# A change to a kernel

A Trainium2 kernel in raw Bass. Each change is traced through the code before it is run; then its result is given, and at the end why.

## The inputs

From the reference program:

~~~python
kernel_name = 'mk_metaformer_d1_conv_nchw128_r4_4e395d'
_drawn_inputs = setup_inputs
def setup_inputs(seed: int=0):
    np.random.seed(seed)
    _w = jnp.asarray
    def _rec_inputs():
        import jax
        import jax.numpy as jnp
        _gk = jax.random.key(seed)
        x = -7.109e-05 + 0.9999 * jax.random.normal(jax.random.fold_in(_gk, 1), (8, 32, 64, 64), jnp.float32)
        return x
    x = _rec_inputs()
    def _L0_conv_setup():
        import jax, jax.numpy as jnp
        import numpy as np
        HEADS = 4
        WS = 8
        EPS = 1e-06
        key = jax.random.key(seed)
        k1, k2, k3 = jax.random.split(key, 3)
        B, C, H, W = (8, 32, 64, 64)
        x = jax.random.normal(k1, (B, C, H, W), dtype=jnp.float32)
        norm_w = jnp.ones((C,), dtype=jnp.float32)
        norm_b = jnp.zeros((C,), dtype=jnp.float32)
        qkv_w = jax.random.normal(k2, (3 * C, C), dtype=jnp.float32) * C ** (-0.5)
        qkv_b = jnp.zeros((3 * C,), dtype=jnp.float32)
        proj_w = jax.random.normal(k3, (C, C), dtype=jnp.float32) * C ** (-0.5)
        proj_b = jnp.zeros((C,), dtype=jnp.float32)
        return {'x': x, 'norm_w': norm_w, 'norm_b': norm_b, 'qkv_w': qkv_w, 'qkv_b': qkv_b, 'proj_w': proj_w, 'proj_b': proj_b}
    _L0_conv_all = _L0_conv_setup()
    _L0_conv_in = {k: v for k, v in _L0_conv_all.items() if k in ('norm_w', 'norm_b', 'qkv_w', 'qkv_b', 'proj_w', 'proj_b')}
    del _L0_conv_all
    def _L0_ffn_setup():
        import jax, jax.numpy as jnp
        import numpy as np
        B, N, D, C, E, K = (8, 2048, 32, 32, 8, 2)
        key = jax.random.key(seed)
        k0, k1, k2 = jax.random.split(key, 3)
        x = jax.random.normal(k0, (B, N, D), dtype=jnp.float32)
        router_w = jax.random.normal(k1, (D, E), dtype=jnp.float32) * 0.05
        router_b = jnp.zeros((E,), dtype=jnp.float32)
        expert_w = jax.random.normal(k2, (E, D, C), dtype=jnp.float32) * (1.0 / np.sqrt(D))
        expert_b = jnp.zeros((E, C), dtype=jnp.float32)
        return {'x': x, 'router_w': router_w, 'router_b': router_b, 'expert_w': expert_w, 'expert_b': expert_b}
    _L0_ffn_all = _L0_ffn_setup()
    _L0_ffn_in = {k: v for k, v in _L0_ffn_all.items() if k in ('router_w', 'router_b', 'expert_w', 'expert_b')}
    del _L0_ffn_all
    return {'x': x, 'L0_conv_norm_w': _L0_conv_in['norm_w'], 'L0_conv_norm_b': _L0_conv_in['norm_b'], 'L0_conv_qkv_w': _L0_conv_in['qkv_w'], 'L0_conv_qkv_b': _L0_conv_in['qkv_b'], 'L0_conv_proj_w': _L0_conv_in['proj_w'], 'L0_conv_proj_b': _L0_conv_in['proj_b'], 'L0_ffn_router_w': _L0_ffn_in['router_w'], 'L0_ffn_router_b': _L0_ffn_in['router_b'], 'L0_ffn_expert_w': _L0_ffn_in['expert_w'], 'L0_ffn_expert_b': _L0_ffn_in['expert_b']}
def setup_inputs(seed=0):
    import zlib
    import numpy as np
    out = dict(_drawn_inputs(seed))
    spreads = {'L0_conv_norm_w': (1.0, 0.2),
     'L0_conv_norm_b': (0.0, 0.1),
     'L0_conv_qkv_b': (0.0, 0.1),
     'L0_conv_proj_b': (0.0, 0.1),
     'L0_ffn_router_b': (0.0, 0.1),
     'L0_ffn_expert_b': (0.0, 0.1)}
    factors = {}
    for name, (base, spread) in spreads.items():
        noise = np.random.default_rng([zlib.crc32(name.encode()), seed]).standard_normal(out[name].shape)
        drawn = base * np.exp(spread * noise) if base else spread * noise
        out[name] = jnp.asarray(drawn.astype(out[name].dtype))
    for name, factor in factors.items():
        out[name] = (out[name] * factor).astype(out[name].dtype)
    return out
~~~

## The kernel

This version passes the check below. Parts that the changes do not touch are left out, as marked.

~~~python
from contextlib import ExitStack
import concourse.bass as bass
from concourse import mybir
B, C, H, W = 8, 32, 64, 64
HEADS, WS, E = 4, 8, 8
D = C // HEADS
TOK = WS * WS
NW = W // WS
P = 128
IMG = P // C
GROUPS = B // IMG
CHUNK = WS * W
BANDS = H // WS
CHUNKS = GROUPS * BANDS
QUAD = 4
QUADS = CHUNKS // QUAD
PAIRS = IMG // 2
HALVES = HEADS // 2
SPLITS = 3
SCALE = float(D) ** -0.5
# ... lines 21 to 31 stand in the diff
ALU = mybir.AluOpType
ACT = mybir.ActivationFunctionType
AX = mybir.AxisListType
def metaformer_block(nc, io):
    x_v = io["x"].rearrange("(g b) c y x -> g (b c) (y x)", b=IMG)
    out_v = io["out"].rearrange("(g b) c (n y) x -> (b c) g n (y x)", b=IMG, y=WS)
    with ExitStack() as ctx:
        def sb(name, shape, dt=F32):
            return ctx.enter_context(nc.sbuf_tensor(name, shape, dt))
        def sem(name):
            return ctx.enter_context(nc.semaphore(name))
        stage = sb("stage", [P, CHUNKS * CHUNK])
# ... lines 44 to 56 stand in the diff
        squares = sb("squares", [P, QUAD, CHUNK])
        probs = sb("probs", [P, 4, CHUNK])
        scaled = [(shifted if k < IMG else probs)[:, k % IMG, :] for k in range(2 * IMG)]
        std = sb("std", [P, PIECE])
        rstd = sb("rstd", [P, PIECE])
        rstd_first = sb("rstd_first", [P, QUADS, PIECE])
        stats = sb("stats", [P, CHUNKS, 6])
# ... lines 64 to 70 left out
        neg_max = sb("neg_max", [P, 4, 2 * PAIRS * HEADS])
        gate_copy = [q_sb, k_sb]
        o_tok = sb("o_tok", [P, 2, 16, 32])
        o_rden = sb("o_rden", [P, 2, 32])
        o_norm = sb("o_norm", [P, 2, 8, 32])
# ... lines 76 to 81 left out
        weights = sb("weights_sb", [P, io["weights"].shape[1]])
        const, at = {}, 0
        for n, dims in WEIGHTS:
            cols = dims[0] * (dims[1] if len(dims) > 1 else 1)
            const[n] = weights[:, at:at + cols]
            if len(dims) > 1:
                const[n] = const[n].rearrange("p (a n) -> p a n", a=dims[0])
            at += cols
            if n == "c_eps":
                first_cols = at
        gate_in = out_sb[:, :, :].rearrange("p u n -> p (u n)")
        gate_sel = sb("gate_sel_sb", [P, 2 * IMG * P], BF16)
        qb_scaled = sb("qb_scaled", [P, 1])
        proj_bias = sb("proj_bias", [P, 1])
# ... lines 96 to 103 stand in the diff
        fold = sb("fold", [P, P])
        last_rows = sb("last_rows", [P, 1])
        psum = ctx.enter_context(nc.psum_tensor("psum", [P, 8, 512], F32))
        bank = [psum[:, i, :] for i in range(8)]
        SHARED, OUT_BANK, TURN_BANKS = 0, 1, (6, 7)
        score_banks = psum[:, 2:6, :]
        x_loaded = [sem(f"x_loaded{q}") for q in range(QUADS)]
        x_start_loaded = sem("x_start_loaded")
        first_loaded = sem("first_loaded")
        weights_loaded = sem("weights_loaded")
        gate_in_loaded = sem("gate_in_loaded")
        filled = sem("filled")
        x_win_ready = sem("x_win_ready")
# ... lines 117 to 119 left out
        ln1, ln2 = norm_sems("ln1"), norm_sems("ln2")
# ... lines 121 to 129 left out
        const_step = sem("const_step")
# ... lines 131 to 140 left out
        score_ps = sem("score_ps")
        max_done = sem("max_done")
# ... lines 143 to 147 left out
        o_recip = sem("o_recip")
        o_normed = sem("o_normed")
        o_back = sem("o_back")
        proj_ps = sem("proj_ps")
        x2_done = sem("x2_done")
        logits_ps = sem("logits_ps")
        gate_step = sem("gate_step")
# ... lines 155 to 161 stand in the diff
        pool_scaled = sem("pool_scaled")
        y_step = sem("y_step")
        summed = sem("summed")
        stored = sem("stored")
# ... lines 166 to 180 stand in the diff
                sp.dma_start(stage[:, q * QUAD * CHUNK + skip:(q + 1) * QUAD * CHUNK],
                             x_v[q // per, :, (q % per) * QUAD * CHUNK + skip:(q % per + 1) * QUAD * CHUNK]
                             ).then_inc(x_loaded[q], 16)
            def move_gates(ats):
                for j, at in enumerate(ats):
# ... lines 186 to 214 stand in the diff
            pool.sem_inc(pool_scaled, PS)
            for t in (mean_flat[:, :], ident_pad[:, :], bias_sel[:, :, :, :].rearrange("p e i c -> p (e i c)")):
                pool.memset(t, 0.0).then_inc(zeroed, 1)
            pool.memset(v_flat, 0.0).then_inc(filled, 1)
            pool.wait_ge(filled, 1)
            for b in range(2):
                pool.memset(v_cols[b * 64:b * 64 + 64, :, :, b, 1, :].rearrange("p u g d -> p (u g) d"),
                            1.0).then_inc(filled, 1)
                pool.wait_ge(filled, 2 + b)
            pool.wait_ge(x_start_loaded, 16)
            for q in range(QUADS):
                pool.wait_ge(x_loaded[q], 16)
                with pool.Fori(q * QUAD, (q + 1) * QUAD) as c:
                    pool.tensor_copy(
                        x_win[:, bass.ds(c * CHUNK, CHUNK)].rearrange("p (win y x) -> p win y x", win=NW, y=WS),
# ... lines 230 to 245 stand in the diff
                                   ALU.mult).then_inc(pool_scaled, 1)
            def store(quad, half, j):
                c = quad * (2 * QUAD) + (half * QUAD + j)
                pool.wait_ge(summed, c + (1 + SUM))
                pool.dma_start(out_v[:, bass.ds(quad, 1), half * QUAD + j, :].rearrange("p a n -> p (a n)"),
                               out_sb[:, j % 2, :]).then_inc(stored, 16)
# ... lines 252 to 263 stand in the diff
                        scale(i * 2 + u, j, 0)
                        if j >= 1:
                            store(i, u, j - 1)
                        scale(i * 2 + u, j, 1)
                        if j >= 1:
# ... lines 269 to 276 stand in the diff
            return slice(0, CHUNK) if half is None else slice(half * CHUNK // 2, (half + 1) * CHUNK // 2)
        def centre(pe, sems, quad, j, source, half=None, banks=(0, 1)):
            c = quad * QUAD + j
            if half != 1:
                pe.wait_ge(sems["squared"], c + (1 + XC - len(banks)))
            one = nc.tensor.matmul(bank[banks[j % len(banks)]][:, cols(half)], const["c_centre"][:, :], source(c, half),
                                   start=True, stop=True)
            if half != 0:
                one.then_inc(sems["centred_ps"], 1)
        def variances(pe, sems, quad, at=2, pieces=range(PIECES)):
            if pieces[0] == 0:
                pe.wait_ge(sems["std_ready"], quad + ONE)
                pe.wait_ge(sems["squared"], quad * QUAD + (QUAD + XC))
            for r in pieces:
                for j in range(QUAD):
                    last = nc.tensor.matmul(bank[at][32 * j:32 * j + 32, 0:PIECE], mean_pieces[r],
                                            squares[:, j, r * PIECE:r * PIECE + PIECE],
                                            start=(r == 0), stop=(r == PIECES - 1), skip_group_check=True)
            if pieces[-1] == PIECES - 1:
                last.then_inc(sems["var_ps"], 1)
        def spread(pe, sems, quad, js, banks, source, pieces=range(PIECES)):
            if pieces[0] == 0:
                pe.wait_ge(sems["rstd_ready"], quad + (1 + ONE))
                pe.wait_ge(sems["normed"], quad * QUAD + (js[-1] + 1 + NORMED - len(banks)))
# ... lines 301 to 307 left out
        def square(act, sems, quad, j, target, banks=(0, 1)):
            c = quad * QUAD + j
            centred = bank[banks[j % len(banks)]]
            act.wait_ge(sems["centred_ps"], c + 1)
            nc.scalar.activation(target[:, bass.ds(c * CHUNK, CHUNK)], centred[:, :], ACT.Copy)
            if j == 0:
                act.wait_ge(sems["var_ps"], quad + ONE)
            nc.scalar.activation(squares[:, j, :], centred[:, :], ACT.Square).then_inc(sems["squared"], 1)
        def deviations(act, sems, quad, eps, at=2):
            act.wait_ge(sems["var_ps"], quad + (1 + ONE))
            act.wait_ge(sems["rstd_ready"], quad + ONE)
            nc.scalar.activation(std[:, :], bank[at][:, 0:PIECE], ACT.Sqrt, bias=eps).then_inc(sems["std_ready"], 1)
        def reciprocals(dve, sems, quad):
            dve.wait_ge(sems["std_ready"], quad + (1 + ONE))
            dve.wait_ge(sems["rstd_ps"], quad * QUAD + ONE)
            nc.vector.reciprocal(rstd[:, :], std[:, :]).then_inc(sems["rstd_ready"], 1)
        def normalise(dve, sems, quad, j, target, banks):
            c = quad * QUAD + j
            at = bass.ds(c * CHUNK, CHUNK)
            dve.wait_ge(sems["rstd_ps"], c + (1 + ONE))
            nc.vector.tensor_tensor(target[:, at], target[:, at], bank[banks[j % len(banks)]][:, :],
                                    ALU.mult).then_inc(sems["normed"], 1)
# ... lines 330 to 333 left out
        def _(pe):
            for s, k in ((proj_ps, ONE), (ln1["var_ps"], ONE), (ln2["var_ps"], ONE),
                         (ln1["rstd_ps"], ONE), (ln2["rstd_ps"], ONE)):
                pe.sem_inc(s, k)
            pe.sem_inc(y_step, Y)
            pe.sem_inc(turned_ps, TURNED)
# ... lines 340 to 342 left out
            def constants(pe):
                pe.wait_ge(const_step, 2)
                for r in range(PIECES):
                    last = nc.tensor.matmul(bank[3 + r // 4][:, r % 4 * P:r % 4 * P + P],
                                            ident_pad[:, PIECES - r:PIECES - r + P], spread_one[:, :],
                                            start=True, stop=True)
                last.then_inc(spread_ps, 1)
            def fold_experts(pe):
                pe.wait_ge(const_step, 7)
                nc.tensor.matmul(bank[7][:, 2 * C:4 * C], fold[:, :], const["c_we"].rearrange("p a n -> p (a n)"),
                                 start=True, stop=False, skip_group_check=True)
                for eh in range(2):
                    nc.tensor.matmul(bank[7][:, (2 + eh) * C:(3 + eh) * C],
                                     bias_sel[:, eh, :, :].rearrange("p i c -> p (i c)"), const["c_eb"][:, 0, 0:C],
                                     start=False, stop=(eh == 1), skip_group_check=True)
            def spread_first(quad, pieces=range(PIECES)):
                spread(pe, ln1, quad, range(QUAD), LN1_BANKS, rstd_first[:, quad, :], pieces)
            for q in range(2):
# ... lines 361 to 374 stand in the diff
                for j in range(QUAD):
                    centre(pe, ln1, q, j, natural)
                    spread_first(q - 2, range(2 * j, 2 * j + 2))
                variances(pe, ln1, q)
            fold_experts(pe)
            nc.tensor.matmul(bank[7][:, 0:1], const["c_wp"][:, :], const["c_vb"][:, :],
# ... lines 381 to 390 left out
            def values(m):
                pe.wait_ge(k_done, m + 1)
                for w in range(NW):
                    for hl in range(2):
                        last = nc.tensor.matmul(bank[SHARED][64 * hl:64 * hl + 64, w * 64:w * 64 + 64],
                                                x_cur[:, w * TOK:w * TOK + TOK], const["c_wv"][:, hl, :],
                                                start=True, stop=True)
                last.then_inc(v_ps, 1)
            def scores(m, u, hf):
# ... lines 400 to 403 left out
                for pp in range(2):
                    for par in range(2):
                        win = hf * 4 + pp * 2 + par
                        for b in range(IMG):
                            rows = slice(C * b, C * b + C)
                            last = nc.tensor.matmul(score_banks[64 * par:64 * par + 64, b, pp * 256:pp * 256 + 256],
                                                    q_two[rows, u, win * TOK:win * TOK + TOK],
                                                    k_head[rows, u, :, win * TOK:win * TOK + TOK], start=True, stop=True)
                last.then_inc(score_ps, 1)
            def turn(n, v):
# ... lines 414 to 444 stand in the diff
                nc.tensor.matmul(bank[at][:, :], const["c_wp"][:, :], o_chan[:, :],
                                 start=True, stop=True).then_inc(proj_ps, 1)
            def tokens(c, half):
                at = cols(half)
                return act_all[:, bass.ds(c * CHUNK + at.start, at.stop - at.start)]
            def chunk(m, u, first=False, final=False):
                before = (m - 1, 1 - u)
                for hf in range(2):
# ... lines 453 to 465 left out
                    elif hf == 0:
                        pe.wait_ge(x2_done, CHUNKS - 2 + X2)
                        pe.wait_ge(v_done, CHUNKS * 2)
# ... lines 469 to 484 left out
                    if hf == 1 and not first:
                        if final:
                            pe.wait_ge(ln2["std_ready"], 1 + ONE)
# ... lines 488 to 514 left out
            def router(quad, half=None):
                if half != 1:
                    pe.wait_ge(ln2["normed"], quad * QUAD + (QUAD + NORMED))
                    pe.wait_ge(ln2["std_ready"], quad + (1 + ONE))
# ... lines 519 to 521 left out
                    one = nc.tensor.matmul(bank[2][32 * j:32 * j + 32, at], const["c_router"][:, 0, 0:C],
                                           t_norm[:, start + at.start:start + at.stop], start=True, stop=True)
                if half != 0:
                    one.then_inc(logits_ps, 1)
# ... lines 526 to 539 left out
            def experts(quad, j, eh):
# ... lines 541 to 544 left out
                for b in range(IMG):
                    last = nc.tensor.matmul(bank[6 + j % 2][32 * b:32 * b + 32, :], experts_sb[:, eh, :],
                                            scaled[eh * IMG + b], start=(eh == 0), stop=(eh == 1),
                                            skip_group_check=True)
                last.then_inc(y_step, 1)
            def next_norm(quad, at):
                if at < 2 * QUAD:
                    centre(pe, ln2, quad, at // 2, tokens, half=at % 2)
                if at in (8, 9):
                    if at == 8:
                        pe.wait_ge(gate_step, (quad - 1) * GATE_OPS + (1 + ONE))
# ... lines 556 to 576 left out
            pe.wait_ge(x2_done, CHUNKS - 1 + X2)
            for j in range(QUAD):
                centre(pe, ln2, 1, j, tokens)
            pe.wait_ge(gate_step, 1 + ONE)
# ... lines 581 to 584 left out
            pe.wait_ge(x2_done, CHUNKS + X2)
            for q in range(QUADS - 2):
                mixture(q, norm_next=True)
            mixture(QUADS - 2, enter=True)
            mixture(QUADS - 1)
        @block.scalar
        def _(act):
            for sems in (ln1, ln2):
# ... lines 593 to 598 stand in the diff
            act.wait_ge(first_loaded, 16)
            nc.scalar.activation(std[:, 0:3], const["c_eps"][:, :], ACT.Sqrt)
            def first_norm(quad):
                for j in range(QUAD):
                    square(act, ln1, quad, j, act_all)
                deviations(act, ln1, quad, const["c_eps"][:, 0:1])
            first_norm(0)
            first_norm(1)
            with act.Fori(0, QUADS - 2) as q:
# ... lines 608 to 620 left out
            def copy_keys(m):
                act.wait_ge(k_ps, m + 1)
                act.wait_ge(k_masks, m)
                nc.scalar.activation(k_sb[:, :], bank[0][:, :], ACT.Identity,
                                     bias=const["c_kb"][:, 0:1]).then_inc(k_done, 1)
            def mask_keys(m, u, h):
                if h == 0:
                    act.wait_ge(k_done, m + 1)
                one = nc.scalar.activation(k_head[:, u, h, :], k_sb[:, :], ACT.Copy,
                                           scale=const["c_masks"][:, IMG + h:IMG + h + 1])
                if h == HEADS - 1:
                    one.then_inc(k_masks, 1)
# ... lines 633 to 638 left out
            def exps(n, w):
                act.wait_ge(turned_ps, n * NW + (w + 1 + TURNED))
                nc.scalar.activation(probs[:, w % 4, :], bank[TURN_BANKS[w % 2]][:, :], ACT.Exp).then_inc(exp_done, 1)
            def chunk(m, u, first=False, final=False):
                for hf in range(2):
# ... lines 644 to 660 left out
                    if hf == 0:
                        if final:
                            square(act, ln2, 0, 1, t_norm, banks=(SHARED,))
                        else:
                            copy_keys(m + 1)
# ... lines 666 to 678 stand in the diff
            act.wait_ge(x_win_ready, CHUNKS)
            copy_queries(0, 0)
            copy_keys(0)
            for h in range(HEADS):
                mask_keys(0, 0, h)
            act.wait_ge(filled, 3)
            copy_values(0, 0)
            instance_deviation(1)
            chunk(0, 0, first=True)
# ... lines 688 to 697 left out
            def gate_exps(quad):
                act.wait_ge(gate_step, quad * GATE_OPS + (10 + ONE))
                nc.scalar.activation(small[:, 5, :], small[:, 4, :], ACT.Exp).then_inc(gate_exp, 1)
            def gate_logits(quad):
                act.wait_ge(logits_ps, quad + 1)
                nc.scalar.activation(logit, bank[2][:, :], ACT.Identity, bias=const["c_rb"][:, 0:1]
                                     ).then_inc(gate_step, 1)
            def gate_copies(quad, step, first=False):
                act.wait_ge(gate_step, quad * GATE_OPS + (step + ONE))
# ... lines 707 to 712 left out
                    one = nc.scalar.activation(gate_parts[:, 1, :], g_a, ACT.Copy)
                one.then_inc(gate_step, 1)
            def copy_gates(quad, j, i):
                c = quad * QUAD + j
# ... lines 717 to 728 stand in the diff
                        if norm_next and (j, i) == (1, 0):
                            deviations(act, ln2, quad + 2, const["c_eps"][:, 1:2])
                        if gate_next and (j, i) == (1, 0):
# ... lines 732 to 734 left out
                                gate_copies(quad + 1, step)
            gate_logits(0)
            layer_norm(1)
# ... lines 738 to 744 stand in the diff
        @block.vector
        def _(dve):
            for s, k in ((ln1["normed"], NORMED), (ln2["normed"], NORMED), (x2_done, X2),
                         (scaled_done, SC), (summed, SUM), (gate_step, ONE),
                         (ln1["rstd_ready"], ONE), (ln2["rstd_ready"], ONE)):
                dve.sem_inc(s, k)
            def statistics(c):
                dve.wait_ge(ln1["normed"], c + (1 + NORMED))
                nc.vector.bn_stats(stats[:, bass.ds(c, 1), :].rearrange("p a s -> p (a s)"),
                                   act_all[:, bass.ds(c * CHUNK, CHUNK)]).then_inc(stats_done, 1)
# ... lines 755 to 758 left out
            def instance_affine(g):
# ... lines 760 to 762 left out
                nc.vector.tensor_scalar(inst[:, 2, g:g + 1], inst[:, 1, g:g + 1], const["c_nw"][:, 0:1], None,
                                        ALU.mult).then_inc(inst_step, 1)
                dve.wait_ge(inst_step, g * 4 + 3)
                nc.vector.tensor_tensor(inst[:, 3, g:g + 1], moments[:, g, 0:1], inst[:, 2, g:g + 1],
                                        ALU.mult).then_inc(inst_step, 1)
# ... lines 768 to 770 left out
                nc.vector.tensor_scalar(inst_t[:, at], inst[:, 3, g:g + 1].to_broadcast([P, BANDS]),
                                        -1.0, const["c_nb"][:, 0:1], ALU.mult, ALU.add).then_inc(affine_ready, 1)
            def first_norm(quad):
                for j in range(QUAD):
                    normalise(dve, ln1, quad, j, act_all, LN1_BANKS)
            def reciprocals_first(quad):
                dve.wait_ge(ln1["std_ready"], quad + (1 + ONE))
                nc.vector.reciprocal(rstd_first[:, bass.ds(quad, 1), :].rearrange("p a n -> p (a n)"), std[:, :]
                                     ).then_inc(ln1["rstd_ready"], 1)
            def constants():
                dve.wait_ge(zeroed, 3)
                dve.wait_ge(first_loaded, 16)
                nc.vector.tensor_copy(mean_flat[:, :].rearrange("p (r q) -> p r q", r=PIECES)[:, :, 0:C:PIECES],
# ... lines 784 to 790 stand in the diff
                                      const["c_ident"][:, 0:E].rearrange("p (e i) -> p e i", e=2)).then_inc(const_step, 1)
                nc.vector.tensor_tensor(block_ones[:, :], const["c_ident"][:, :], const["c_centre"][:, :],
                                        ALU.subtract).then_inc(const_step, 1)
                nc.vector.tensor_reduce(last_rows[:, :], const["c_ident"][:, C - 1:P:C], AX.X, ALU.add
                                        ).then_inc(const_step, 1)
                dve.wait_ge(const_step, 5)
                nc.vector.tensor_scalar(last_rows[:, :], last_rows[:, :], -float(C), None, ALU.mult
                                        ).then_inc(const_step, 1)
                dve.wait_ge(const_step, 6)
                nc.vector.scalar_tensor_tensor(out=fold[:, :], in0=block_ones[:, :], scalar=last_rows[:, 0:1],
                                               in1=const["c_ident"][:, :], op0=ALU.mult, op1=ALU.add
                                               ).then_inc(const_step, 1)
                dve.wait_ge(spread_ps, 1)
                nc.vector.tensor_copy(spread_pieces[:, :, :].rearrange("p (a r) n -> p a (r n)", a=2),
                                      psum[:, 3:5, :]).then_inc(spread_ready, 1)
# ... lines 806 to 812 left out
            dve.wait_ge(weights_loaded, 16)
# ... lines 814 to 820 left out
            for j in range(QUAD):
                normalise(dve, ln1, QUADS - 1, j, act_all, LN1_BANKS)
                if j >= 1:
                    statistics((QUADS - 1) * QUAD + j - 1)
            dve.wait_ge(bias_ps, 1)
            nc.vector.tensor_tensor(proj_bias[:, :], bank[7][:, 0:1], const["c_pb"][:, :],
                                    ALU.add).then_inc(biases_ready, 1)
            nc.vector.tensor_copy(experts_sb[:, :, :].rearrange("p a n -> p (a n)"), bank[7][:, 2 * C:4 * C]
                                  ).then_inc(experts_ready, 1)
            statistics(CHUNKS - 1)
# ... lines 831 to 845 stand in the diff
                t = o_tok[:, hf, :, :]
                nc.vector.transpose(t.rearrange("p g c -> p (g c)"), bank[OUT_BANK][:, :]).then_inc(o_turned, 1)
# ... lines 848 to 861 stand in the diff
                nc.vector.transpose(o_chan[:, hf * 256:hf * 256 + 256],
                                    o_norm[:, hf, :, :].rearrange("p g c -> p (g c)")).then_inc(o_back, 1)
            def residual(n, bank_at=0):
                dve.wait_ge(proj_ps, n + 1 + ONE)
                at = bass.ds(n * CHUNK, CHUNK)
                nc.vector.scalar_tensor_tensor(out=act_all[:, at], in0=bank[bank_at][:, :], scalar=proj_bias[:, 0:1],
                                               in1=x_win[:, at], op0=ALU.add, op1=ALU.add).then_inc(x2_done, 1)
# ... lines 869 to 883 stand in the diff
                    reciprocals(dve, ln2, 0)
            chunk(0, first=True)
            with dve.Fori(0, CHUNKS // 2 - 1) as i:
                chunk(i * 2 + 1)
                chunk(i * 2 + 2)
            chunk(CHUNKS - 1, final=True)
# ... lines 890 to 895 stand in the diff
            def g(t):
                return t.rearrange("p (g e) -> p g e", e=E)
            v = nc.vector
            rank8 = const["c_rank"][:, :].unsqueeze(1).to_broadcast([P, CHUNK // E, E])
            best, second, best_rank, second_rank, gap, e_gap, total, p_best, p_second = range(9)
            def gates(quad, n):
                dve.wait_ge(gate_step, quad * GATE_OPS + (n + ONE))
# ... lines 903 to 949 left out
            def combine(quad, j):
                c = quad * QUAD + j
                dve.wait_ge(y_step, c * 2 + (2 + Y))
                dve.wait_ge(out_free, c + 1)
                nc.vector.tensor_tensor(
                    out_sb[:, j % 2, :].rearrange("p (y win x) -> p win y x", win=NW, y=WS),
                    bank[6 + j % 2][:, :].rearrange("p (win y x) -> p win y x", win=NW, y=WS),
                    act_all[:, bass.ds(c * CHUNK, CHUNK)].rearrange("p (win y x) -> p win y x", win=NW, y=WS),
                    ALU.add).then_inc(summed, 1)
            def mixture(quad, gate_next=False, norm_next=False):
# ... lines 960 to 968 stand in the diff
                            dve.wait_ge(y_step, c * 2 + (k // IMG + 1))
                        if k % IMG != 0:
                            dve.wait_ge(gate_ps, c * 8 + (k + 1))
                            nc.vector.tensor_tensor(scaled[k], x_rep[:, j // 2, k % IMG, j % 2, :],
                                                    gate_bank(k, not norm_next), ALU.mult).then_inc(scaled_done, 1)
                        if gate_next and n < GATE_OPS and n not in ACT_STEPS:
                            gates(quad + 1, n)
                        if norm_next and n == 10:
                            reciprocals(dve, ln2, quad + 2)
# ... lines 978 to 995 left out
def _layout(i):
# ... lines 997 to 1031 left out
    c = {
# ... lines 1033 to 1035 left out
        "c_eps": np.tile(np.array([EPS_CONV, EPS_FFN, EPS_INST], f), (P, 1)),
# ... lines 1037 to 1042 left out
        "c_router": router.reshape(P, QUAD, P), "c_rb": np.tile(w["ffn_router_b"], P // E).reshape(P, 1),
        "c_rank": np.tile(np.arange(E, 0, -1, dtype=f), (P, 1)),
# ... lines 1045 to 1062 left out
~~~

## The check

Each version is built for the chip and then run in the instruction-level simulator with its race detector on. The run must end, and the outputs must be finite and agree with the reference within bounds. A version can fail by a data race, a semaphore race, a deadlock, NaN or inf, wrong values, a read of memory that it has not written, or a refusal by the build. The simulator fills memory that was never written with NaN and refuses most reads of bytes that still belong to an earlier tile.

## Change 1, to the kernel above

~~~diff
--- before.py
+++ after.py
@@ -21,11 +21,10 @@
 EPS_CONV, EPS_FFN, EPS_INST = 1e-6, 1e-5, 1e-6
 PIECES = 8
 PIECE = CHUNK // PIECES
-WEIGHTS = (("c_centre", (P,)), ("c_mean", (C,)), ("c_spread", (QUAD, P)), ("c_eps", (3,)),
+WEIGHTS = (("c_centre", (P,)), ("c_mean", (C,)), ("c_eps", (3,)), ("c_ident", (P,)), ("c_spread", (QUAD, P)),
            ("c_wq", (P,)), ("c_wk", (P,)), ("c_wv", (2, IMG * C // 2)), ("c_qb", (1,)), ("c_kb", (1,)), ("c_vb", (1,)),
            ("c_wp", (P,)), ("c_pb", (1,)), ("c_nw", (1,)), ("c_nb", (1,)), ("c_masks", (IMG + HEADS,)),
-           ("c_ident", (P,)), ("c_router", (QUAD, P)), ("c_rb", (1,)), ("c_rank", (E,)),
-           ("c_we", (2, C)), ("c_eb", (QUAD, P)))
+           ("c_router", (QUAD, P)), ("c_rb", (1,)), ("c_rank", (E,)), ("c_we", (2, C)), ("c_eb", (QUAD, P)))
 FAR = -3.0e38
 F32 = mybir.dt.float32
 BF16 = mybir.dt.bfloat16
@@ -44,13 +43,13 @@
         x_win = sb("x_win", [P, CHUNKS * CHUNK])
         act_all = sb("act_all", [P, CHUNKS * CHUNK])
         half = 2 * IMG * CHUNK
-        q_two = sb("q_two", [P, 2, CHUNK])
+        q_two = stage[:, 0:2 * CHUNK].rearrange("p (u n) -> p u n", u=2)
         k_head = stage[:, half:2 * half].rearrange("p (u h n) -> p u h n", u=2, h=HEADS)
         x_rep = stage[:, :].rearrange("p (v b j n) -> p v b j n", v=2, b=IMG, j=2)
         t_norm = x_win
         window_work = sb("window_work", [P, 4 * CHUNK])
         shifted = window_work[:, :].rearrange("p (s n) -> p s n", s=4)
-        shifted_unit = window_work[:, :].rearrange("p (u s g k) -> p u (s g) k", u=2, s=2, k=TOK)
+        shifted_unit = window_work[:, :].rearrange("p (u b h k) -> p u b h k", u=2, b=IMG, k=TOK)
         out_sb = sb("out_sb", [P, 2, CHUNK])
         v_cols = sb("v_cols", [P, 2, NW * IMG * HALVES, 2, 2, D])
         v_flat = v_cols[:].rearrange("p u g b n d -> p (u g b n d)")
@@ -96,8 +95,9 @@
         experts_sb = sb("experts_sb", [P, 2, C])
         mean_flat = sb("mean_flat", [P, PIECES * (C + 1)])
         mean_pieces = [mean_flat[:, r * C:r * C + C] for r in range(PIECES)]
-        ident_pad = sb("ident_pad", [P, PIECES + P])
-        spread_one = sb("spread_one", [P, P])
+        ident_pad = sb("ident_pad", [P, PIECES + P], BF16)
+        spread_one = sb("spread_one", [P, P], BF16)
+        ones = sb("ones", [IMG, CHUNK])
         spread_pieces = sb("spread_pieces", [P, PIECES, P])
         bias_sel = sb("bias_sel", [P, 2, IMG, C])
         block_ones = sb("block_ones", [P, P])
@@ -155,7 +155,8 @@
         gate_exp = sem("gate_exp")
         gates_in = [sem(f"gates_in{j}") for j in range(QUAD)]
         x_rep_in = [sem(f"x_rep_in{u}") for u in range(2)]
-        x_rep_pool = sem("x_rep_pool")
+        x_rep_act = [sem(f"x_rep_act{u}") for u in range(2)]
+        last_set = sem("last_set")
         gate_ps = sem("gate_ps")
         scaled_done = sem("scaled_done")
         gate_copied = sem("gate_copied")
@@ -166,15 +167,14 @@
         out_free = sem("out_free")
         XC, NORMED, X2, TURNED, EXP, SC, Y, PS, SUM, OUT, ONE = 2, 4, 3, 2, 2, 2, 2, 2, 2, 2, 1
         GATE_OPS = 25
-        POOL_IMAGES = 1
-        REPEATS = (IMG * IMG * 16, (IMG - POOL_IMAGES) * IMG * 16)
+        REPEATS, ACT_REPEATS = IMG * IMG * 16, IMG // 2 * IMG * 16
         DVE_UNITS = 2 * IMG - 2
         ACT_STEPS = (0, 21, 23)
         block = ctx.enter_context(nc.Block())
         @block.sync
         def _(sp):
             per = BANDS // QUAD
-            start = 2 * CHUNK
+            start = CHUNK
             sp.dma_start(stage[:, 0:start], x_v[0, :, 0:start]).then_inc(x_start_loaded, 16)
             for q in range(QUADS):
                 skip = start if q == 0 else 0
@@ -186,29 +186,40 @@
                     for s in range(SPLITS):
                         sp.dma_start(gate_rows[32 * s:32 * s + 32, bass.ds(at, CHUNK)],
                                      gate_parts[32 * j:32 * j + 32, s, :]).then_inc(gates_in[j], 16)
-            def repeat_tokens(at, pair):
-                for b in range(IMG if pair == 0 else IMG - POOL_IMAGES):
+            def repeat_tokens(at, pair, images=range(IMG // 2)):
+                for b in images:
                     for e in range(IMG):
-                        sp.dma_start(x_rep[32 * e:32 * e + 31, pair, b, :, :].rearrange("p j n -> p (j n)"),
-                                     t_norm[32 * b:32 * b + 31, bass.ds(at, 2 * CHUNK)]).then_inc(x_rep_in[pair], 16)
+                        sp.dma_start(x_rep[32 * e:32 * e + 32, pair, b, :, :].rearrange("p j n -> p (j n)"),
+                                     t_norm[32 * b:32 * b + 32, bass.ds(at, 2 * CHUNK)]).then_inc(x_rep_in[pair], 16)
+            def last_channels(quad):
+                sp.wait_ge(logits_ps, quad + 1)
+                at = quad * (QUAD * CHUNK)
+                sp.dma_start(t_norm[C - 1:P:C, bass.ds(at, QUAD * CHUNK)].rearrange("p (j n) -> p j n", j=QUAD),
+                             ones[:, :].unsqueeze(1).to_broadcast([IMG, QUAD, CHUNK])).then_inc(last_set, 16)
             first = [j * CHUNK for j in range(QUAD)]
-            sp.wait_ge(ln2["normed"], QUAD + NORMED)
             sp.wait_ge(filled, 5)
-            repeat_tokens(first[0], 0)
-            sp.wait_ge(filled, 6)
-            repeat_tokens(first[2], 1)
+            last_channels(0)
+            sp.wait_ge(last_set, 16)
+            repeat_tokens(first[0], 0, range(IMG))
+            repeat_tokens(first[2], 1, range(IMG))
+            last_channels(1)
             sp.wait_ge(gate_step, GATE_OPS + ONE)
             move_gates(first)
-            with sp.Fori(0, QUADS - 1) as q:
+            def quad_ahead(q, after=True):
                 used0, used1 = sp.snap(q * (2 * QUAD) + (4 + Y)), sp.snap(q * (2 * QUAD) + (8 + Y))
                 split = sp.snap(q * GATE_OPS + (2 * GATE_OPS + ONE))
                 ats = [sp.snap(q * (QUAD * CHUNK) + (QUAD + j) * CHUNK) for j in range(QUAD)]
                 sp.wait_ge(y_step, used0)
+                sp.wait_ge(last_set, sp.snap(q * 16 + 32))
                 repeat_tokens(ats[0], 0)
                 sp.wait_ge(gate_step, split)
                 move_gates(ats)
                 sp.wait_ge(y_step, used1)
                 repeat_tokens(ats[2], 1)
+                if after:
+                    last_channels(q + 2)
+            for q in range(QUADS - 1):
+                quad_ahead(q, after=(q + 2 < QUADS))
         @block.gpsimd
         def _(pool):
             pool.sem_inc(out_free, OUT)
@@ -230,16 +241,24 @@
                         stage[:, bass.ds(c * CHUNK, CHUNK)].rearrange("p (y win x) -> p win y x", win=NW, y=WS),
                     ).then_inc(x_win_ready, 1)
             pool.memset(gate_rows[:, :], 0.0).then_inc(filled, 1)
-            pool.wait_ge(x_win_ready, CHUNKS)
-            pool.wait_ge(ln1["centred_ps"], CHUNKS)
-            pool.memset(stage[:, 0:half], 1.0).then_inc(filled, 1)
-            pool.wait_ge(score_ps, 2 * CHUNKS)
-            pool.memset(stage[:, half:2 * half], 1.0).then_inc(filled, 1)
-            pool.wait_ge(filled, 6)
+            pool.memset(ones[:, :], 1.0).then_inc(filled, 1)
+            def divide(n, hf):
+                pool.wait_ge(o_recip, n * 2 + (hf + 1))
+                t = o_tok[:, hf, :, :]
+                for p in range(PAIRS):
+                    last = pool.tensor_tensor(
+                        o_norm[:, hf, :, p * 16:p * 16 + 16].rearrange("p g (b d) -> p g b d", b=2),
+                        t[:, p * 8:p * 8 + 8, :].rearrange("p g (b n d) -> p g b n d", b=2, n=2)[:, :, :, 0, :],
+                        o_rden[:, hf, p * 16:p * 16 + 16].rearrange("p (g b) -> p g b", b=2).unsqueeze(3)
+                        .to_broadcast([P, 8, 2, D]), ALU.mult)
+                last.then_inc(o_normed, 1)
+            with pool.Fori(0, CHUNKS) as n:
+                for hf in range(2):
+                    divide(n, hf)
             def scale(quad, j, i):
                 c = quad * QUAD + j
                 if j % 2 == 0 and i == 0:
-                    pool.wait_ge(x_rep_in[j // 2], quad * REPEATS[j // 2] + REPEATS[j // 2])
+                    pool.wait_ge(x_rep_in[j // 2], quad * (REPEATS - ACT_REPEATS) + REPEATS)
                 pool.wait_ge(gate_copied, c * 2 + (i + 1))
                 pool.wait_ge(y_step, c * 2 + (i + 1))
                 pool.tensor_tensor(scaled[i * IMG], x_rep[:, j // 2, 0, j % 2, :], gate_copy[i][:, :],
@@ -252,12 +271,6 @@
             def left(quad, half, j):
                 pool.wait_ge(stored, quad * (2 * QUAD * 16) + (half * QUAD + j + 1) * 16)
                 pool.sem_inc(out_free, 1)
-            def repeat_tokens(quad, b):
-                at = (quad * QUAD + 2) * CHUNK
-                pool.wait_ge(y_step, quad * (2 * QUAD) + Y)
-                for e in range(IMG):
-                    pool.dma_start(x_rep[32 * e:32 * e + 31, 1, b, :, :].rearrange("p j n -> p (j n)"),
-                                   t_norm[32 * b:32 * b + 31, bass.ds(at, 2 * CHUNK)]).then_inc(x_rep_pool, 16)
             with pool.Fori(0, QUADS // 2) as i:
                 for u in range(2):
                     for j in range(QUAD):
@@ -269,8 +282,6 @@
                             left(i, u, j - 1)
                         if j == 0 and u == 1:
                             left(i, 0, QUAD - 1)
-                        if j < POOL_IMAGES:
-                            repeat_tokens(i * 2 + u, IMG - 1 - j)
                     store(i, u, QUAD - 1)
                 left(i, 1, QUAD - 1)
         def cols(half):
@@ -361,14 +372,13 @@
                 for j in range(QUAD):
                     if q == 0 and j == 0:
                         pe.wait_ge(x_start_loaded, 16)
-                    if j == (2 if q == 0 else 0):
+                    if j == (1 if q == 0 else 0):
                         pe.wait_ge(x_loaded[q], 16)
                     centre(pe, ln1, q, j, natural)
                 if q == 0:
+                    constants(pe)
                     pe.wait_ge(mean_ready, 1)
                 variances(pe, ln1, q)
-                if q == 0:
-                    constants(pe)
             pe.wait_ge(spread_ready, 1)
             for q in range(2, QUADS):
                 pe.wait_ge(x_loaded[q], 16)
@@ -414,31 +424,28 @@
                 if v % 2 == 0:
                     pe.wait_ge(shifted_done, n * 4 + (v // 2 + 1))
                 pe.wait_ge(exp_done, n * NW + (v + 1))
-                unit, pp = v // 2, v % 2
-                for half_b in range(2):
-                    for hh in range(HALVES):
-                        k = half_b * HALVES + hh
-                        at = pp * 256 + hh * P
-                        last = nc.tensor.transpose(bank[TURN_BANKS[v % 2]][:, k * P:k * P + P],
-                                                   shifted[:, unit % 2 * 2 + half_b, at:at + P], const["c_ident"][:, :])
+                unit, hh = v // 2, v % 2
+                for b in range(IMG):
+                    heads = shifted_unit[:, unit % 2, b, HALVES * hh:HALVES * hh + HALVES, :]
+                    last = nc.tensor.transpose(bank[TURN_BANKS[v % 2]][:, b * P:b * P + P],
+                                               heads.rearrange("p h k -> p (h k)"), const["c_ident"][:, :])
                 last.then_inc(turned_ps, 1)
             def weigh(n, u, v):
-                hf, ip, pp = v // 4, v // 2 % 2, v % 2
+                hf, pp, hh = v // 4, v // 2 % 2, v % 2
                 if v == 0:
                     pe.wait_ge(v_done, n * 2 + 2)
                 if v % 4 == 0:
                     pe.wait_ge(o_turned, n * 2 + hf)
                 pe.wait_ge(exp_done, n * NW + (v + 1 + EXP))
                 for par in range(2):
-                    for hh in range(HALVES):
-                        for half_b in range(2):
-                            b, win = ip * 2 + half_b, hf * 4 + pp * 2 + par
-                            at, k = hh * 256 + (win % 4) * TOK, half_b * HALVES + hh
-                            last = nc.tensor.matmul(
-                                bank[OUT_BANK][C * b:C * b + C, at:at + TOK],
-                                v_cols[:, u, (win * IMG + b) * HALVES + hh, :, :, :].rearrange("p b n d -> p (b n d)"),
-                                probs[:, v % 4, k * P + par * TOK:k * P + par * TOK + TOK],
-                                start=True, stop=True)
+                    win = pp * 2 + par
+                    at = hh * 256 + win * TOK
+                    for b in range(IMG):
+                        group = ((hf * 4 + win) * IMG + b) * HALVES + hh
+                        last = nc.tensor.matmul(bank[OUT_BANK][C * b:C * b + C, at:at + TOK],
+                                                v_cols[:, u, group, :, :, :].rearrange("p b n d -> p (b n d)"),
+                                                probs[:, v % 4, b * P + par * TOK:b * P + par * TOK + TOK],
+                                                start=True, stop=True)
                 last.then_inc(pv_ps, 1)
             def project(n, at=SHARED):
                 pe.wait_ge(o_back, n * 2 + 2)
@@ -593,6 +600,8 @@
                 act.sem_inc(sems["squared"], XC)
                 act.sem_inc(sems["std_ready"], ONE)
             act.sem_inc(exp_done, EXP)
+            for u in range(2):
+                act.sem_inc(x_rep_act[u], ONE)
             act.dma_start(weights[:, 0:first_cols], io["weights"][:, 0:first_cols]).then_inc(first_loaded, 16)
             act.dma_start(weights[:, first_cols:], io["weights"][:, first_cols:]).then_inc(weights_loaded, 16)
             act.dma_start(gate_in, io["gate_sel"]).then_inc(gate_in_loaded, 16)
@@ -666,13 +675,16 @@
                     exps(m, 4 * hf)
                     if hf == 0 and final:
                         square(act, ln2, 0, 2, t_norm, banks=(SHARED,))
+                    elif hf == 0:
+                        mask_keys(m + 1, 1 - u, 0)
                     elif not final:
-                        mask_keys(m + 1, 1 - u, 2 * hf)
+                        mask_keys(m + 1, 1 - u, 3)
                     exps(m, 4 * hf + 1)
                     if hf == 0 and final:
                         square(act, ln2, 0, 3, t_norm, banks=(SHARED,))
-                    elif not final:
-                        mask_keys(m + 1, 1 - u, 2 * hf + 1)
+                    elif hf == 0:
+                        mask_keys(m + 1, 1 - u, 1)
+                        mask_keys(m + 1, 1 - u, 2)
             instance_deviation(0)
             act.wait_ge(affine_ready, 1)
             current(0)
@@ -717,12 +729,23 @@
                 act.wait_ge(gate_ps, c * 8 + (i * IMG + 1))
                 act.wait_ge(pool_scaled, c * 2 + (i + 1))
                 nc.scalar.activation(gate_copy[i][:, :], bank[4][:, :], ACT.Copy).then_inc(gate_copied, 1)
+            def repeat_tokens(quad, pair, b):
+                act.wait_ge(y_step, (quad - 1) * 2 * QUAD + (4 * pair + 4 + Y))
+                act.wait_ge(last_set, quad * 16 + 16)
+                at = (quad * QUAD + 2 * pair) * CHUNK
+                for e in range(IMG):
+                    act.dma_start(x_rep[32 * e:32 * e + 32, pair, b, :, :].rearrange("p j n -> p (j n)"),
+                                  t_norm[32 * b:32 * b + 32, at:at + 2 * CHUNK]).then_inc(x_rep_act[pair], 16)
             def mixture(quad, gate_next=False, norm_next=False):
                 if gate_next:
                     gate_logits(quad + 1)
                 for j in range(QUAD):
                     for i in range(2):
                         copy_gates(quad, j, i)
+                        if j == 0 and quad > 0:
+                            repeat_tokens(quad, 1, 2 + i)
+                        if j == 2 and quad + 1 < QUADS:
+                            repeat_tokens(quad + 1, 0, 2 + i)
                         if norm_next and j == 0:
                             square(act, ln2, quad + 2, 2 * i, t_norm)
                             square(act, ln2, quad + 2, 2 * i + 1, t_norm)
@@ -738,7 +761,7 @@
             gate_exps(0)
             for step in (21, 23):
                 gate_copies(0, step, first=True)
-            with act.Fori(0, QUADS - 2) as q:
+            for q in range(QUADS - 2):
                 mixture(q, gate_next=True, norm_next=True)
             mixture(QUADS - 2, gate_next=True)
             mixture(QUADS - 1)
@@ -784,7 +807,7 @@
                                       const["c_mean"][:, 0:C:PIECES].unsqueeze(1).to_broadcast([P, PIECES, IMG])
                                       ).then_inc(mean_ready, 1)
                 nc.vector.tensor_reduce(spread_one[:, :], const["c_spread"].rearrange("p j n -> p n j"),
-                                        AX.X, ALU.add).then_inc(const_step, 1)
+                                        AX.X, ALU.max).then_inc(const_step, 1)
                 dve.wait_ge(weights_loaded, 16)
                 nc.vector.tensor_copy(ident_pad[:, PIECES:PIECES + P], const["c_ident"][:, :]).then_inc(const_step, 1)
                 nc.vector.tensor_copy(bias_sel[:, :, :, C - 1],
@@ -831,15 +854,16 @@
             instance_moments(1)
             dve.wait_ge(gate_in_loaded, 16)
             nc.vector.tensor_copy(gate_sel[:, :], gate_in)
-            def shift(m, hf, ip):
-                unit = hf * 2 + ip
+            def shift(m, hf, pp):
+                unit = hf * 2 + pp
                 dve.wait_ge(score_ps, m * 2 + (hf + 1))
-                t = score_banks[:, 2 * ip:2 * ip + 2, :].rearrange("p b (g k) -> p (b g) k", k=TOK)
-                nc.vector.tensor_reduce(neg_max[:, unit, :], t, AX.X, ALU.max, negate=True).then_inc(max_done, 1)
+                t = score_banks[:, :, pp * 256:pp * 256 + 256].rearrange("p b (h k) -> p b h k", k=TOK)
+                m_t = neg_max[:, unit, :].rearrange("p (b h) -> p b h", h=HEADS)
+                nc.vector.tensor_reduce(m_t, t, AX.X, ALU.max, negate=True).then_inc(max_done, 1)
                 dve.wait_ge(max_done, m * 4 + (unit + 1))
                 dve.wait_ge(turned_ps, m * NW + (2 * unit - 2 + TURNED))
-                nc.vector.tensor_tensor(shifted_unit[:, unit % 2, :, :], t,
-                                        neg_max[:, unit, :].unsqueeze(2).to_broadcast([P, 2 * PAIRS * HEADS, TOK]),
+                nc.vector.tensor_tensor(shifted_unit[:, unit % 2, :, :, :], t,
+                                        m_t.unsqueeze(3).to_broadcast([P, IMG, HEADS, TOK]),
                                         ALU.add).then_inc(shifted_done, 1)
             def divide(n, hf):
                 dve.wait_ge(pv_ps, n * NW + (4 * hf + 4))
@@ -848,14 +872,6 @@
                 dve.wait_ge(o_turned, n * 2 + (hf + 1))
                 nc.vector.reciprocal(o_rden[:, hf, :], t.rearrange("p g (b n d) -> p (g b) n d", b=2, n=2)[:, :, 1, 0]
                                      ).then_inc(o_recip, 1)
-                dve.wait_ge(o_recip, n * 2 + (hf + 1))
-                for p in range(PAIRS):
-                    last = nc.vector.tensor_tensor(
-                        o_norm[:, hf, :, p * 16:p * 16 + 16].rearrange("p g (b d) -> p g b d", b=2),
-                        t[:, p * 8:p * 8 + 8, :].rearrange("p g (b n d) -> p g b n d", b=2, n=2)[:, :, :, 0, :],
-                        o_rden[:, hf, p * 16:p * 16 + 16].rearrange("p (g b) -> p g b", b=2).unsqueeze(3)
-                        .to_broadcast([P, 8, 2, D]), ALU.mult)
-                last.then_inc(o_normed, 1)
             def turn_back(n, hf):
                 dve.wait_ge(o_normed, n * 2 + (hf + 1))
                 dve.wait_ge(proj_ps, n + ONE)
@@ -869,15 +885,15 @@
             def chunk(m, first=False, final=False):
                 for hf in range(2):
                     shift(m, hf, 0)
+                    if not first:
+                        turn_back(m - 1, hf)
                     shift(m, hf, 1)
                     if hf == 0 and first:
                         instance_affine(1)
                     if hf == 0 and not first:
                         divide(m - 1, 1)
-                        turn_back(m - 1, 1)
                     if hf == 1:
                         divide(m, 0)
-                        turn_back(m, 0)
                     if hf == 1 and not first:
                         residual(m - 1)
                 if final:
@@ -890,6 +906,7 @@
             for j in range(QUAD):
                 normalise(dve, ln2, 0, j, t_norm, LN2_FIRST)
             divide(CHUNKS - 1, 1)
+            turn_back(CHUNKS - 1, 0)
             turn_back(CHUNKS - 1, 1)
             def wide(k):
                 return small[:, k, :].unsqueeze(2).to_broadcast([P, CHUNK // E, E])
@@ -960,9 +977,8 @@
                 for j in range(QUAD):
                     c = quad * QUAD + j
                     if j % 2 == 0:
-                        dve.wait_ge(x_rep_in[j // 2], quad * REPEATS[j // 2] + REPEATS[j // 2])
-                    if j == 2:
-                        dve.wait_ge(x_rep_pool, quad * (POOL_IMAGES * IMG * 16) + POOL_IMAGES * IMG * 16)
+                        dve.wait_ge(x_rep_in[j // 2], quad * (REPEATS - ACT_REPEATS) + REPEATS)
+                        dve.wait_ge(x_rep_act[j // 2], quad * ACT_REPEATS + ONE)
                     for k in range(2 * IMG):
                         n = j * 2 * IMG + k
                         if k % IMG == 1:
~~~

### Trace

**Step 1. The hunks in order.**
- WEIGHTS: `c_ident` and `c_spread` both move behind `c_eps`.
- Buffers: `q_two` becomes `stage[:, 0:2 * CHUNK]`. `shifted_unit` is viewed as (u, b, h, k).
- `ident_pad` and `spread_one` become BF16. `ones` is new.
- Semaphores: `x_rep_act` (two) and `last_set` are new, `x_rep_pool` goes. REPEATS becomes 256 and ACT_REPEATS is 128.
- sync: the first load is one chunk. `last_channels` writes rows 31, 63, 95, 127 of `t_norm`. Repeats copy 32 rows, and the quad loop is unrolled.
- gpsimd: the stage memsets go, `ones` is filled, `divide` arrives, and the Pool repeats go.
- tensor: `x_loaded` is awaited at j = 1, `constants(pe)` runs before `variances`, and `turn`/`weigh` are re-indexed.
- scalar: preloads of `x_rep_act`, reordered `mask_keys`, two images repeated by DMA, an unrolled loop.
- vector: `spread_one` reduces with max. `shift` works by window pair. The multiply leaves `divide`, `turn_back` moves later, and the x_rep waits change.

**Step 2. The weight layout.** The loop sets `first_cols = at` when `n == "c_eps"`, and the diff does not touch that line.
- Before: c_centre 128 + c_mean 32 + c_spread 512 + c_eps 3 = 675 columns under `first_loaded`.
- After: 128 + 32 + 3 = 163 columns. `c_ident` occupies 163:291 and `c_spread` occupies 291:803. Both now arrive by the second DMA, `weights[:, first_cols:]`, which signals `weights_loaded`.

Who reads them before that signal? In `constants()` on Vector the order is `wait_ge(zeroed, 3)`, `wait_ge(first_loaded, 16)`, the `mean_flat` copy (columns 128:160, covered), then `tensor_reduce(spread_one[:, :], const["c_spread"]...)`, and only then `dve.wait_ge(weights_loaded, 16)`. The `c_ident` copy into `ident_pad` follows the wait and is covered. The `c_spread` read precedes it.

**Step 3. Does something else order that read?** `zeroed` comes from Pool memsets that wait for no weights. Scalar issues both weight DMAs back to back, with separate semaphores. The Trainium skill's DMA page says that DMAs through the same engine are not ordered, and that only the full completion count of a DMA shows that its data has landed. `first_loaded` at 16 therefore says nothing about columns 291:803.

The call to `constants()` stands in omitted lines. The printed top-level `dve.wait_ge(weights_loaded, 16)` comes after that omitted stretch. `variances(pe, ln1, 0)` needs `mean_ready` from `constants()`, so the call must come before the first norm. No printed line ahead of it waits for the weights. The read and the DMA write of `c_spread` are unordered.

**Step 4. The early PE block.** `constants(pe)` waits `const_step` 2: one increment from the reduce, one from `ident_pad`. Vector reaches both without any variance, so moving the call forward makes no cycle. Both matmul operands are BF16 together. Max into BF16 is not an accumulation. It equals the sum if the four `c_spread` slices are nonnegative with one nonzero per place; the values are left out.

**Step 5. `q_two` over stage chunks 0 and 1.** Do natural reads of `stage` remain? Scalar passes `x_win_ready` at 16 before `copy_queries(0, 0)`, which ends Pool's reads. It has also consumed the `centred_ps` increments of LN1. Closed for both readers.

**Step 6. x_rep over `q_two` and `k_head`.** SP waits `filled` 5: v_flat 1, two column fills 3, gate_rows 4, ones 5. `last_channels(0)` then waits `logits_ps` 1, from router(0), which PE issues after every `scores` call. Matmuls complete in program order, so the stage operands are finished with.

**Step 7. Counts of the repeats.** Quad 0: SP sends 4 images × 4 × 16 = 256 per pair, and the waits ask 0 + 256. Quad 1: SP adds 128, and the waits ask 384. Scalar adds 2 × 4 × 16 = 128 onto the preload 1, and Vector asks 129. Quad 3: 3 × 128 + 256 = 640 and 385, both reached. Pool reads only image 0, which SP carries.
`last_set`: 16 before the first repeats, then 32 for quad 1, 48 for quad 2, 64 for quad 3. Scalar's `quad * 16 + 16` gives the same values.

**Step 8. Reuse of x_rep by Scalar.** For quad 1, pair 0, it waits `y_step` 0 + 4 + 2, so chunks 0 and 1 are done. Pair 1 waits 10, all of quad 0. Those products need gate copies that Scalar has already issued by j = 2 or by the next j = 0. No cycle appears in the printed lines.

**Step 9. Pool `divide`.** Vector runs turn_back(m-1,0), divide(m-1,1), turn_back(m-1,1), divide(m,0). Take m = 1: divide(1,0) rewrites `o_tok[0]` after turn_back(0,0) waited `o_normed` 1, so Pool has finished with it. `o_norm[0]` is rewritten only after o_recip(1,0), behind turn_back(0,0). At the end divide(15,1) comes before turn_back(15,0) and turn_back(15,1), which ask 31 and 32 of 32 increments. GpSimd touches only SBUF here.
Where PE issues project(m-1) relative to scores(m, u, 1) is left out, so the effect of the later turn_back(m-1,1) on that chain cannot be decided.

**Step 10. `turn` and `weigh`.** v = 3: unit 1, hh 1. The transpose input is heads 2:4 of image b from pair pp = 1, going to columns b*128. `weigh` takes hf 0, pp 1, hh 1, windows 2 and 3, and reads b*128 + par*64. The partitions hold (head in pair, key), as in `v_cols`. Consistent. Key masks run 0, 1, 2, then 3, and `k_masks` is still raised at 3.

**Step 11. Forecast.** The first fault is the `c_spread` read in Vector's `constants()`. It is unordered against the second weights DMA on every schedule, at the start of the kernel. The same read may also find unwritten bytes or NaN, but the missing order is the root and is what a race detector should name. The omitted PE order is only a secondary doubt.

Verdict before the run: it fails with a data race (chance of passing: 4 in 100).

### Result

The version read memory that it had not written, or went out of bounds.

~~~text
RuntimeError: Attempt to read data for sbuf tensor weights_sb (id: 33) accessed memory that's uninitialized
~~~

## Trying a fix

Steps 2 and 3 found this fault. The message's `weights_sb` is the tensor `weights`; its `c_spread` slice, columns 291:803 behind the 163 of `first_loaded`, is still unwritten at Vector's reduce. The `weights_loaded` wait must precede that reduce; the shorter first load then stays.

~~~diff
--- before.py
+++ after.py
@@ -807,7 +807,7 @@
                                       const["c_mean"][:, 0:C:PIECES].unsqueeze(1).to_broadcast([P, PIECES, IMG])
                                       ).then_inc(mean_ready, 1)
+                dve.wait_ge(weights_loaded, 16)
                 nc.vector.tensor_reduce(spread_one[:, :], const["c_spread"].rearrange("p j n -> p n j"),
                                         AX.X, ALU.max).then_inc(const_step, 1)
-                dve.wait_ge(weights_loaded, 16)
                 nc.vector.tensor_copy(ident_pad[:, PIECES:PIECES + P], const["c_ident"][:, :]).then_inc(const_step, 1)
                 nc.vector.tensor_copy(bias_sel[:, :, :, C - 1],
~~~

The full count of the second weights DMA now precedes the `c_spread` read, and the `c_ident` readers keep their wait. Scalar issues that DMA without waiting for Vector, so the move closes no cycle, and `const_step` keeps its count and order. The remaining risk is a second fault hidden behind this early stop: the max over left-out `c_spread` values, or the PE order around the later `turn_back`. A pass is likely. Chance of passing: 88 in 100.

The patched version passed the check.

The pass confirms that waiting for the second transfer ahead of the reduce closes the fault; the patched version was not run on a chip. The patch cures it and keeps the smaller first load. Before the change the reduce could run while the second transfer was under way; with the new layout it cannot, because that transfer carries its input. Putting `c_spread` back ahead of `c_eps` would also cover the read, at the cost of a larger first load.

## Why change 1 failed

The rule, from the Trainium skill's DMA page, is that only the full completion count of a DMA shows that its data has landed. Before the change the layout protected the reduce: `c_spread` sat at 160:672, inside the first transfer's 675 columns.

A chip would be exposed too (not run): nothing orders the read after the transfer, so stale bytes could enter `spread_one` and, through `constants(pe)`, `spread_pieces`.

The trace in hindsight. Steps 2 and 3 reached the real cause. Step 11 went wrong on the report: "the missing order is the root and is what a race detector should name". It assumed, without checking, that a race report would come ahead of the unwritten-memory report, though it had itself noted that the read "may also find unwritten bytes or NaN".

The printed check lists "a read of memory that it has not written" as its own failure. These columns have a single printed writer, the DMA `weights[:, first_cols:]`, so a read that precedes its landing finds no older data from this kernel. Scalar issues that DMA behind the first one, and one small copy stands between Vector's wait on the first one and the reduce. That made the unwritten read the likelier first report.

The other counts recheck: 640 and 385 for quad 3, `last_set` up to 64, `filled` 5, and 31 and 32 for `o_normed`. The `turn_back` doubt of step 9 rests on left-out lines; the patched version keeps that code and passes the check.

To carry over. When a packed constant table that is loaded in more than one DMA is reordered, recompute the split columns and check that each reader is ordered after the full count of the DMA that now carries its columns, by its own wait or through another engine that has waited. If the unordered read is of bytes with no earlier writer, weigh an unwritten-memory report ahead of a race report.
